# A change to a kernel

A Trainium2 kernel in raw Bass. Each change is traced through the code before it is run; then its result is given, and at the end why.

## The inputs

From the reference program:

~~~python
kernel_name = 'mk_conv_preact_d1_conv_nchw256_d2cb5a'
_drawn_inputs = setup_inputs
def setup_inputs(seed: int = 0):
    np.random.seed(seed)
    _w = jnp.asarray
    def _rec_inputs():
        import jax
        import jax.numpy as jnp
        _gk = jax.random.key(seed)
        x = -0.0003957 + 1 * jax.random.normal(jax.random.fold_in(_gk, 1), (16, 256, 56, 56), jnp.float32)
        return x
    x = _rec_inputs()
    def _L0_conv_setup():
        import jax, jax.numpy as jnp
        import numpy as np
        DIM, K, B, H, W = (256, 7, 16, 56, 56)
        EPS = 1e-05
        def _conv(x, w, pad, groups=1):
            return jax.lax.conv_general_dilated(x, w, window_strides=(1, 1), padding=[(pad, pad), (pad, pad)], dimension_numbers=('NCHW', 'OIHW', 'NCHW'), feature_group_count=groups)
        def _bn(x, g, b, m, v):
            scale = g / jnp.sqrt(v + EPS)
            bias = b - m * scale
            return x * scale[None, :, None, None] + bias[None, :, None, None]
        def _silu(x):
            return x * jax.nn.sigmoid(x)
        key = jax.random.key(seed)
        ks = jax.random.split(key, 12)
        f = lambda k_, shp, s=0.05: jax.random.normal(k_, shp, jnp.float32) * s
        d = {'x': jax.random.normal(ks[0], (B, DIM, H, W), jnp.float32), 'w3': f(ks[1], (DIM, DIM, 3, 3)), 'g1': 1.0 + f(ks[2], (DIM,)), 'b1': f(ks[3], (DIM,)), 'm1': f(ks[4], (DIM,)), 'v1': jax.random.uniform(ks[4], (DIM,), jnp.float32) + 0.5, 'w1': f(ks[5], (DIM, DIM, 1, 1)), 'g2': 1.0 + f(ks[6], (DIM,)), 'b2': f(ks[7], (DIM,)), 'm2': f(ks[8], (DIM,)), 'v2': jax.random.uniform(ks[8], (DIM,), jnp.float32) + 0.5, 'dw7': f(ks[9], (DIM, 1, 7, 7)), 'dwk': f(ks[10], (DIM, 1, K, K)), 'g3': 1.0 + f(ks[11], (DIM,)), 'b3': f(ks[11], (DIM,)), 'm3': f(ks[11], (DIM,)), 'v3': jax.random.uniform(ks[11], (DIM,), jnp.float32) + 0.5}
        return d
    _L0_conv_all = _L0_conv_setup()
    _L0_conv_in = {k: v for k, v in _L0_conv_all.items() if k in ('w3', 'g1', 'b1', 'm1', 'v1', 'w1', 'g2', 'b2', 'm2', 'v2', 'dw7', 'dwk', 'g3', 'b3', 'm3', 'v3', )}
    del _L0_conv_all
    return {
        "x": x,
        "L0_conv_w3": _L0_conv_in["w3"],
        "L0_conv_g1": _L0_conv_in["g1"],
        "L0_conv_b1": _L0_conv_in["b1"],
        "L0_conv_m1": _L0_conv_in["m1"],
        "L0_conv_v1": _L0_conv_in["v1"],
        "L0_conv_w1": _L0_conv_in["w1"],
        "L0_conv_g2": _L0_conv_in["g2"],
        "L0_conv_b2": _L0_conv_in["b2"],
        "L0_conv_m2": _L0_conv_in["m2"],
        "L0_conv_v2": _L0_conv_in["v2"],
        "L0_conv_dw7": _L0_conv_in["dw7"],
        "L0_conv_dwk": _L0_conv_in["dwk"],
        "L0_conv_g3": _L0_conv_in["g3"],
        "L0_conv_b3": _L0_conv_in["b3"],
        "L0_conv_m3": _L0_conv_in["m3"],
        "L0_conv_v3": _L0_conv_in["v3"],
    }
def setup_inputs(seed=0):
    import zlib
    import numpy as np
    out = dict(_drawn_inputs(seed))
    spreads = {}
    factors = {'L0_conv_b1': 3.752,
     'L0_conv_m1': 3.216,
     'L0_conv_g2': 3.666,
     'L0_conv_b2': 3.26,
     'L0_conv_m2': 3.269,
     'L0_conv_b3': 3.17,
     'L0_conv_m3': 3.018}
    for name, (base, spread) in spreads.items():
        noise = np.random.default_rng([zlib.crc32(name.encode()), seed]).standard_normal(out[name].shape)
        drawn = base * np.exp(spread * noise) if base else spread * noise
        out[name] = jnp.asarray(drawn.astype(out[name].dtype))
    for name, factor in factors.items():
        out[name] = (out[name] * factor).astype(out[name].dtype)
    return out
~~~

## The kernel

This version passes the check below. Parts that the changes do not touch are left out, as marked.

~~~python
from contextlib import ExitStack
import numpy as np
import concourse.bass as bass
from concourse import mybir
F32 = mybir.dt.float32
F16 = mybir.dt.float16
ALU = mybir.AluOpType
ACT = mybir.ActivationFunctionType
AXX = mybir.AxisListType.X
P = 128
B, C, H, W = 16, 256, 56, 56
HW = H * W
CT = C // P
GROUP_C = C // 32
GN_EPS = 1e-5
BN_EPS = 1e-5
XS = 32.0
WS = 256.0
K7 = 7
R7 = K7 // 2
STRIPS = 4
SW = W // STRIPS
PITCH = SW + 2 * R7
STRIP_PITCH = (H + R7) * PITCH
REACH = R7 * PITCH + R7
OUT_BLOCKS = -(-((STRIPS - 1) * STRIP_PITCH + PITCH * (H - 1) + SW) // P)
TAP_BLOCKS = 2
assert P + 2 * REACH <= TAP_BLOCKS * P
LEAD = REACH
IN_BLOCKS = OUT_BLOCKS + 1
STRIP = TAP_BLOCKS * P
VEC = STRIP + P
CC = 8
CHUNKS = C // CC
BH = B // 2
IN_BATCHES = -(-IN_BLOCKS // 4)
OUT_BATCHES = -(-OUT_BLOCKS // 4)
KW = 6
WPAD = W + 2
STEP_ROWS = H // 2
X_ROWS = STEP_ROWS + 1
QUADS = STEP_ROWS // 4
N3 = QUADS * W
NT = STEP_ROWS * W
LOW_SIZE = CT * KW * 3 * C + CT * X_ROWS * W
HIGH_SIZE = 4 * CT * NT + 3 * CT * KW * QUADS * WPAD + 2 * N3
def strip_centre():
    return LEAD + P - 1
def build(nc, x, w3, g1, b1, m1, v1, w1, g2, b2, m2, v2, dw7, dwk, g3, b3, m3, v3, ident_d, gmat_d, out):
    root = ExitStack()
    def sb(ctx, name, shape, dt=F32):
        return ctx.enter_context(nc.sbuf_tensor(name, shape, dt))
    def sem(name):
        return root.enter_context(nc.semaphore(name))
    x3 = x.rearrange("b c h w -> b c (h w)")
    out3 = out.rearrange("b c h w -> b c (h w)")
    vec_d = nc.dram_tensor("strip_vectors", [C, 2, VEC], F16, kind="Internal").ap()
    dw_d = nc.dram_tensor("depthwise_out", [B, C, HW], F32, kind="Internal").ap()
    st_d = nc.dram_tensor("gn_stats", [B, C, 2], F32, kind="Internal").ap()
    with root:
        pair = [root.enter_context(nc.psum_tensor(f"pair{i}", [P, 1024], F32)) for i in range(2)]
        bank = [root.enter_context(nc.psum_tensor(f"bank{i}", [P, 512], F32)) for i in (0, 1, 6, 7)]
        bank[2:2] = [pair[i][:, h * 512:(h + 1) * 512] for i in range(2) for h in range(2)]
        mem = Memory()
        mem.ident = sb(root, "ident", [P, P])
        mem.dw_scale = sb(root, "dw_scale", [P, CT])
        mem.scale1 = sb(root, "scale1", [P, CT])
        mem.bias1 = sb(root, "bias1", [P, CT])
        mem.fold3 = sb(root, "fold3", [P, CT])
        mem.bias3 = sb(root, "bias3", [P, CT])
        mem.stp = [sb(root, f"stp{h}", [P, CT, 2]) for h in range(2)]
        mem.mid = sb(root, "mid", [P, 2 * HW + IN_BLOCKS * P])
        mem.low = sb(root, "low", [P, LOW_SIZE])
        mem.high = sb(root, "high", [P, HIGH_SIZE])
        mem.wt, at = view(mem.low, 0, [CT, KW, 3, 2, C], F16)
        mem.X = [view(mem.low, at, [CT, X_ROWS, W])[0], view(mem.mid, 0, [CT, X_ROWS, W])[0]]
        mem.first_loaded = [sem(f"first_image_loaded{h}") for h in range(2)]
        mem.o_stored = [sem(f"depthwise_stored{s}") for s in range(2)]
# ... lines 79 to 82 left out
class Memory:
    pass
def view(region, at, shape, dt=F32):
    n = int(np.prod(shape)) // (1 if dt == F32 else 2)
    flat = region[:, at:at + n]
    if dt != F32:
        flat = flat.bitcast(dt)
    names = "abcdef"[:len(shape)]
    if len(shape) > 1:
        flat = flat.rearrange(f"p ({' '.join(names)}) -> p {' '.join(names)}", **dict(zip(names, shape)))
    return flat, at + n
def half_image(x3, st_d, b, h):
    r = 0 if h == 0 else STEP_ROWS - 1
    rows = x3[bass.ds(b, 1), :, r * W:(r + X_ROWS) * W].rearrange("a (k p) q -> p k (a q)", p=P)
    return rows, st_d[bass.ds(b, 1)].rearrange("a (k p) v -> p k (a v)", p=P)
def wait(eng, sem, value):
    if not isinstance(value, int) or value > 0:
        eng.wait_ge(sem, value)
def depthwise(nc, sb, sem, bank, pair, mem, weights, ident_d, dw7, dwk, x3, vec_d, dw_d, st_d, gmat_d):
    T, BK = bank[0:2], bank[6:8]
    GS = T[0]
    w3, w1, bn1, bn2, bn3 = weights
    ident, dw_scale = mem.ident, mem.dw_scale
    with ExitStack() as ctx:
        gmat = sb(ctx, "gmat", [P, P])
        Xa = [mem.mid[:, s * HW:(s + 1) * HW] for s in range(2)]
        Xp = mem.mid[:, 2 * HW:2 * HW + IN_BLOCKS * P]
        wk, at = view(mem.mid, 0, [CT, KW, 3, C])
        ws, at = view(mem.mid, at, [3, C])
        wh, _ = view(mem.mid, at, [3, C])
        wn, at = view(mem.low, 0, [CT, C, 9])
        wc, at = view(mem.low, at, [CT, C])
        d_shape, s_shape = [2, 2 * CC, IN_BLOCKS * BH], [CC, 2, STRIP]
        d0, at = view(mem.low, at, d_shape, F16)
        s0, _ = view(mem.low, at, s_shape, F16)
        wt = mem.wt
        at, Oc = 0, []
# ... lines 120 to 122 left out
        d1, at = view(mem.high, at, d_shape, F16)
        s1, at = view(mem.high, at, s_shape, F16)
        D, S, Y = [d0, d1], [s0, s1], []
        O, at = view(mem.high, at, [OUT_BLOCKS * P])
# ... lines 127 to 130 left out
        dwa, at = view(mem.high, y_at, [CT, K7 * K7])
        dwb, at = view(mem.high, at, [CT, K7 * K7])
        vec, at = view(mem.high, at, [CT, VEC])
        vech, _ = view(mem.high, at, [CT, 2, VEC], F16)
        dmax, dmin, dinv = (sb(ctx, n, [P, CT]) for n in ("dmax", "dmin", "dinv"))
        pn = sb(ctx, "pn", [P, 3, 4, CT])
        sd, rs, rt, fold = (sb(ctx, n, [P, 3, CT]) for n in ("sd", "rs", "rt", "fold"))
        wmax, wmin, winv = (sb(ctx, n, [P, CT]) for n in ("wmax", "wmin", "winv"))
# ... lines 139 to 144 left out
        one = sb(ctx, "one", [P, 1])
# ... lines 146 to 148 left out
        w_loaded, bn_loaded = sem("w_loaded"), sem("bn_loaded")
        w_step, bn_sqrt = sem("weight_steps"), sem("bn_sqrt")
        wt_full = [sem(f"wt_full{i}") for i in range(2)]
# ... lines 152 to 154 left out
        xp_ready = sem("xp_ready")
        t_full = [sem(f"t_full{i}") for i in range(2)]
        t_high = [sem(f"t_high{i}") for i in range(2)]
        t_low = [sem(f"t_low{i}") for i in range(2)]
        s_loaded = [sem(f"s_loaded{s}") for s in range(2)]
        cv_full = [sem(f"cv_full{i}") for i in range(2)]
        cv_free = [sem(f"cv_free{i}") for i in range(2)]
        bk_full, bk_free, packed = sem("bk_full"), sem("bk_free"), sem("packed")
        o_stored = mem.o_stored
        st_stored = [sem(f"st_stored{s}") for s in range(2)]
        q_pieces, q_aggr, q_gmean = sem("bn_pieces"), sem("bn_aggr"), sem("group_mean")
        q_diff, q_dev, q_gvar = sem("mean_diff"), sem("deviation"), sem("group_var")
        q_var, q_newton = sem("group_var_scaled"), sem("rsqrt_steps")
        q_std, q_rstd = sem("group_std"), sem("group_rstd")
        def chunks(eng, step):
            for n in range(2):
                step(n, 0, n)
            with eng.Fori(1, CHUNKS // 2 - 2) as m:
                step(m * 2, m, 0)
                step(m * 2 + 1, m, 1)
            for n in range(CHUNKS - 4, CHUNKS):
                step(n, n // 2, n % 2)
        def has(n, last):
            return not isinstance(n, int) or n <= last
        def is_step(n, k):
            return isinstance(n, int) and n == k
        def blocks_of(k, count):
            return range(4 * k, min(4 * k + 4, count))
        SLOTS = 2 * CC
        OUT_AT = SLOTS - OUT_BATCHES
        PIECES = 7
        strip_at = [min(STRIPS - 1, (512 * k + 511) // STRIP_PITCH) for k in range(OUT_BATCHES)]
        strip_in = [min(STRIPS - 1, (512 * k + 511 - LEAD + R7) // STRIP_PITCH) for k in range(IN_BATCHES)]
        batch_of = [(s * STRIP_PITCH + (H - 1) * PITCH + SW - 1) // 512 for s in range(STRIPS)]
        BATCHES = [(co, ci, k) for co in range(CT) for k in range(KW) for ci in range(CT)]
        WT_AT = SLOTS - len(BATCHES) // 2
        BN_STEPS = 12
        SCALE_STEPS = BN_STEPS + 8 * CT
        WEIGHT_STEPS = SCALE_STEPS + 11 * CT
        FILTER_STEPS = 11
        block = ctx.enter_context(nc.Block())
        @block.gpsimd
        def _(pool):
            def load_x(n, m, s):
                wait(pool, xp_ready, (n - 1) * STRIPS)
                src = x3[:, bass.ds(n * CC, CC), :].rearrange("b c q -> c b q")
                pool.dma_start(Xa[s], src).then_inc(xa_loaded[s], 16)
            nc.gpsimd.memset(one[:], 1.0).then_inc(s_one, 1)
            ones = one[:].unsqueeze(2).to_broadcast([P, H, SW])
            pool.wait_ge(s_one, 1)
            def pack(n, m, s):
                for k in range(STRIPS):
                    if k == 0:
                        wait(pool, o_stored[s], m * 16)
                    pool.wait_ge(bk_free, n * OUT_BATCHES + batch_of[k] + 1)
                    at = k * STRIP_PITCH
                    src = O[:, at:at + H * PITCH].rearrange("p (y x) -> p y x", x=PITCH)[:, :, 0:SW]
                    dst = Oc[s].rearrange("p (y x) -> p y x", x=W)[:, :, k * SW:(k + 1) * SW]
                    nc.gpsimd.tensor_tensor(dst, src, ones, ALU.mult).then_inc(packed, 1)
            for s in range(2):
                pool.dma_start(Xa[s], x3[:, s * CC:(s + 1) * CC, :].rearrange("b c q -> c b q")
                               ).then_inc(xa_loaded[s], 16)
            nc.gpsimd.memset(Xp, 0.0).then_inc(s_zero, 1)
            for s in range(2):
                load_x(2 + s, 1, s)
            def step(n, m, s):
                if not is_step(n, 0):
                    pack(n - 1, m - 1 + s, 1 - s)
                if has(n, CHUNKS - 5):
                    load_x(n + 4, m + 2, s)
                if is_step(n, CHUNKS - 1):
                    pool.wait_ge(cv_full[1], (CHUNKS - 1) * CC // 2)
                    first_half(0)
            def first_half(h):
                for s in range(2):
                    pool.wait_ge(st_stored[s], 16 * CHUNKS // 2)
                rows, stats = half_image(x3, st_d, 0, h)
                pool.dma_start(mem.X[h].rearrange("p k y x -> p k (y x)"), rows
                               ).then_inc(mem.first_loaded[h], 16)
                pool.dma_start(mem.stp[h][:], stats).then_inc(mem.first_loaded[h], 16)
            chunks(pool, step)
            for i in range(2):
                pool.wait_ge(wt_full[i], len(BATCHES) // 2)
            first_half(1)
            pack(CHUNKS - 1, CHUNKS // 2 - 1, 1)
        @block.sync
        def _(sp):
            with nc.allow_non_contiguous_dma(reason="small"):
                sp.dma_start(dwa, dw7.rearrange("(k p) o y x -> p k (o y x)", p=P)).then_inc(s_dw, 16)
                sp.dma_start(dwb, dwk.rearrange("(k p) o y x -> p k (o y x)", p=P)).then_inc(s_dw, 16)
            sp.dma_start(gmat[:], gmat_d).then_inc(s_const, 16)
            sp.dma_start(ident[:], ident_d).then_inc(s_const, 16)
            sp.wait_ge(s_filter, FILTER_STEPS)
            for k in range(CT):
                sp.dma_start(vec_d[k * P:(k + 1) * P], vech[:, k]).then_inc(s_vec, 16)
            sp.wait_ge(s_vec, 16 * CT)
            def load_strips(n, s):
                v = vec_d[bass.ds(n * CC, CC)]
                src = bass.AP(v.tensor, v.offset, [[1, P], [VEC, CC * 2], [1, STRIP]])
                sp.dma_start(S[s].rearrange("p c z m -> p (c z) m"), src).then_inc(s_loaded[s], 16)
            def store_stats(n, s):
                sp.wait_ge(q_rstd, n + 1)
                dst = st_d[:, bass.ds(n * CC, CC), :].rearrange("b c v -> c b v")
                sp.dma_start(dst, st[s][:]).then_inc(st_stored[s], 16)
            def store_out(n, s):
                sp.wait_ge(packed, n * STRIPS + STRIPS)
                dst = dw_d[:, bass.ds(n * CC, CC), :].rearrange("b c q -> c b q")
                sp.dma_start(dst, Oc[s]).then_inc(o_stored[s], 16)
            for s in range(2):
                load_strips(s, s)
            with nc.allow_non_contiguous_dma(reason="one value per channel"):
                for i, bns in enumerate((bn1, bn2, bn3)):
                    for j, a in enumerate(bns):
                        sp.dma_start(pn[:, i, j, :], a.rearrange("(k p) -> p k", p=P)).then_inc(bn_loaded, 16)
            for s in range(2):
                store_stats(s, s)
            sp.dma_start(wn.rearrange("p k i t -> p k (i t)"),
                         w3.rearrange("(k p) i y x -> p k (i y x)", p=P)).then_inc(w_loaded, 16)
            sp.dma_start(wc, w1.rearrange("(k p) i y x -> p k (i y x)", p=P)).then_inc(w_loaded, 16)
            def step(n, m, s):
                if has(n, CHUNKS - 3):
                    store_stats(n + 2, s)
                    sp.wait_ge(cv_full[1], (n + 1) * (CC // 2))
                    load_strips(n + 2, s)
                if not is_step(n, 0):
                    store_out(n - 1, 1 - s)
            chunks(sp, step)
            store_out(CHUNKS - 1, 1)
            for s in range(2):
                sp.wait_ge(st_stored[s], 16 * CHUNKS // 2)
        @block.tensor
        def _(pe):
            def group_mean(n):
                wait(pe, t_low[0], n * (IN_BATCHES // 2))
                pe.wait_ge(q_aggr, n + 1)
                nc.tensor.matmul(GS[:, 0:1], gmat[:], mv[:, 0:1], start=True, stop=True).then_inc(q_gmean, 1)
            def group_var(n):
                pe.wait_ge(q_dev, n + 1)
                nc.tensor.matmul(GS[:, 1:2], gmat[:], dev[:, 1:2], start=True, stop=True).then_inc(q_gvar, 1)
            def transpose_in(n, k):
                if k == 0:
                    pe.wait_ge(q_var, n + 1)
                if k == 0 or strip_in[k] > strip_in[k - 1]:
                    pe.wait_ge(xp_ready, n * STRIPS + strip_in[k] + 1)
                wait(pe, t_low[k % 2], n * (IN_BATCHES // 2) + k // 2)
                for j, b in enumerate(blocks_of(k, IN_BLOCKS)):
                    last = nc.tensor.transpose(T[k % 2][:, j * P:(j + 1) * P], Xp[:, b * P:(b + 1) * P], ident[:])
                last.then_inc(t_full[k % 2], 1)
            def transpose_out(n, s, k):
                if k == 0:
                    for i in range(2):
                        pe.wait_ge(cv_free[i], (n + 1) * (CC // 2))
                wait(pe, bk_free, n * OUT_BATCHES + k - 1)
                for j, b in enumerate(blocks_of(k, OUT_BLOCKS)):
                    last = nc.tensor.transpose(BK[k % 2][:, j * P:(j + 1) * P], Y[s][:, b, :], ident[:])
                last.then_inc(bk_full, 1)
            def convolve(n, s, c, h):
                if c == 0 and h == 0:
                    for i in range(2):
                        pe.wait_ge(t_low[i], (n + 1) * (IN_BATCHES // 2))
                    pe.wait_ge(s_loaded[s], (n - s) * 8 + 16)
                if h == 0:
                    wait(pe, cv_free[c % 2], n * (CC // 2) + c // 2)
                acc = pair[c % 2][:, h * 512:h * 512 + OUT_BLOCKS * BH]
                for z, (hs, hd) in enumerate(((0, 0), (0, 1), (1, 0))):
# ... lines 320 to 324 left out
                if h == 1:
                    last.then_inc(cv_full[c % 2], 1)
            def weights_batch(n):
                co, ci, k = BATCHES[n]
                if n == 0:
                    pe.wait_ge(w_step, WEIGHT_STEPS)
                pe.wait_ge(t_low[n % 2], CHUNKS * (IN_BATCHES // 2))
                wait(pe, wt_low[n % 2], n // 2)
                for d in range(3):
                    last = nc.tensor.transpose(T[n % 2][:, d * P:(d + 1) * P],
                                               wk[:, co, k, d, ci * P:(ci + 1) * P], ident[:])
                last.then_inc(wt_full[n % 2], 1)
            pe.wait_ge(s_const, 32)
            group_mean(0)
# ... lines 339 to 362 left out
        def _(act):
            def take_high(n, s, k):
                nb = len(blocks_of(k, IN_BLOCKS))
                act.wait_ge(t_full[k % 2], n * (IN_BATCHES // 2) + k // 2 + 1)
                dst = D[s][:, 0, :, 4 * k * BH:(4 * k + nb) * BH].rearrange("p g (k b) -> p k g b", b=BH)
                src = T[k % 2][:, 0:nb * P].rearrange("p (k g b) -> p k g b", g=2 * CC, b=BH)
                nc.scalar.copy(dst, src).then_inc(t_high[k % 2], 1)
            def take_conv(n, s, c):
                act.wait_ge(cv_full[c % 2], n * (CC // 2) + c // 2 + 1)
                dst = Y[s][:, :, c * B:(c + 1) * B].rearrange("p k (h b) -> p h k b", b=BH)
                src = pair[c % 2][:].rearrange("p (h q) -> p h q", h=2)[:, :, 0:OUT_BLOCKS * BH]
                nc.scalar.copy(dst, src.rearrange("p h (k b) -> p h k b", b=BH)).then_inc(cv_free[c % 2], 1)
            def take_out(n, k):
                if k == 0 or strip_at[k] > strip_at[k - 1]:
                    wait(act, packed, n * STRIPS - STRIPS + strip_at[k] + 1)
                act.wait_ge(bk_full, n * OUT_BATCHES + k + 1)
                blocks = blocks_of(k, OUT_BLOCKS)
                dst = O[:, blocks[0] * P:(blocks[-1] + 1) * P].rearrange("p (k m) -> p k m", m=P)
                src = BK[k % 2][:, 0:len(blocks) * P].rearrange("p (k m) -> p k m", m=P)
                nc.scalar.copy(dst, src[:, :, ::-1]).then_inc(bk_free, 1)
            def group_std(n):
                act.wait_ge(q_var, n + 1)
                nc.scalar.activation(std[:], var[:], ACT.Sqrt).then_inc(q_std, 1)
            def weights_high(n):
                co, ci, k = BATCHES[n]
                act.wait_ge(wt_full[n % 2], n // 2 + 1)
                nc.scalar.copy(wt[:, ci, k, :, 0, co * P:(co + 1) * P],
                               T[n % 2][:, 0:3 * P].rearrange("p (d m) -> p d m", m=P)).then_inc(wt_high[n % 2], 1)
            group_std(0)
            for k in range(IN_BATCHES):
                take_high(0, 0, k)
            group_std(1)
            act.wait_ge(w_step, 1)
            nc.scalar.activation(sd[:], pn[:, :, 3, :], ACT.Sqrt).then_inc(bn_sqrt, 1)
            act.wait_ge(s_vec, 16 * CT)
            def step(n, m, s):
                for j in range(SLOTS):
                    if j % 2 == 1:
                        take_conv(n, s, j // 2)
                    if not is_step(n, 0) and j >= OUT_AT:
                        take_out(n - 1, j - OUT_AT)
                    if has(n, CHUNKS - 2) and j < IN_BATCHES:
                        take_high(n + 1, 1 - s, j)
                    if has(n, CHUNKS - 3) and j == 12:
                        group_std(n + 2)
                    if is_step(n, CHUNKS - 1) and j >= WT_AT:
                        for i in range(2):
                            weights_high(2 * (j - WT_AT) + i)
            chunks(act, step)
            for k in range(OUT_BATCHES):
                take_out(CHUNKS - 1, k)
        @block.vector
        def _(dve):
            def stat_piece(n, m, s, k):
                if k == 0:
                    dve.wait_ge(xa_loaded[s], m * 16 + 16)
                size = HW // PIECES
                nc.vector.bn_stats(bn[:, k, :], Xa[s][:, k * size:(k + 1) * size]).then_inc(q_pieces, 1)
            def stat_pieces_done(n):
                dve.wait_ge(q_pieces, (n + 1) * PIECES)
            def stat_aggregate(n):
                nc.vector.bn_aggr(mv[:], bn[:].rearrange("p k v -> p (k v)")).then_inc(q_aggr, 1)
            def stat_deviation(n, m, s):
                dve.wait_ge(q_gmean, n + 1)
                wait(dve, st_stored[s], m * 16)
                wait(dve, xp_ready, n * STRIPS)
                nc.vector.tensor_scalar(neg[:], GS[:, 0:1], -1.0, None, ALU.mult)
                nc.vector.tensor_tensor(dev[:, 0:1], mv[:, 0:1], GS[:, 0:1], ALU.subtract).then_inc(q_diff, 1)
                dve.wait_ge(q_diff, n + 1)
                nc.vector.scalar_tensor_tensor(dev[:, 1:2], dev[:, 0:1], dev[:, 0:1], mv[:, 1:2],
                                               ALU.mult, ALU.add).then_inc(q_dev, 1)
            def stat_variance(n):
                dve.wait_ge(q_gvar, n + 1)
                nc.vector.tensor_scalar(var[:], GS[:, 1:2], GN_EPS, 1.0 / (XS * XS),
                                        ALU.add, ALU.mult).then_inc(q_var, 1)
            def stat_scale(n, s):
                r, t, u = (newton[:, i:i + 1] for i in range(3))
                dve.wait_ge(q_std, n + 1)
                nc.vector.reciprocal(r, std[:]).then_inc(q_newton, 1)
                dve.wait_ge(q_newton, n * 4 + 1)
                nc.vector.scalar_tensor_tensor(t, r, r, var[:], ALU.mult, ALU.mult).then_inc(q_newton, 1)
# ... lines 444 to 449 left out
            def normalise(n, s, k):
                if k == 0 and not is_step(n, 0):
                    dve.wait_ge(t_full[(IN_BATCHES - 1) % 2], n * (IN_BATCHES // 2))
                lo, hi = max(0, k * SW - R7), min(W, (k + 1) * SW + R7)
                skip = lo - (k * SW - R7)
                at = LEAD - R7 + k * STRIP_PITCH
                dst = Xp[:, at:at + H * PITCH].rearrange("p (y x) -> p y x", x=PITCH)[:, :, skip:skip + hi - lo]
                src = Xa[s].rearrange("p (y x) -> p y x", x=W)[:, :, lo:hi]
                nc.vector.tensor_scalar(dst, src, neg[:], st[s][:, 1:2], ALU.add, ALU.mult).then_inc(xp_ready, 1)
            def take_low(n, s, k):
                nb = len(blocks_of(k, IN_BLOCKS))
                dve.wait_ge(t_high[k % 2], n * (IN_BATCHES // 2) + k // 2 + 1)
                high, low = (D[s][:, z, :, 4 * k * BH:(4 * k + nb) * BH].rearrange("p g (k b) -> p k g b", b=BH)
                             for z in range(2))
                src = T[k % 2][:, 0:nb * P].rearrange("p (k g b) -> p k g b", g=2 * CC, b=BH)
                nc.vector.tensor_tensor(low, src, high, ALU.subtract).then_inc(t_low[k % 2], 1)
            def prepare_filters():
                done = 0
                def link(ins, hold=True):
                    nonlocal done
                    ins.then_inc(s_filter, 1)
                    done += 1
                    if hold:
                        dve.wait_ge(s_filter, done)
                link(nc.vector.memset(vec, 0.0), False)
                dve.wait_ge(s_dw, 32)
# ... lines 476 to 493 left out
            def link(ins, hold=True):
                nonlocal done
                ins.then_inc(w_step, 1)
                done += 1
                if hold:
                    dve.wait_ge(w_step, done)
            def bn_variance():
                dve.wait_ge(bn_loaded, 16 * 12)
                link(ts(pn[:, :, 3, :], pn[:, :, 3, :], BN_EPS, None, ALU.add), False)
            def prepare_bn():
                var = pn[:, :, 3, :]
                dve.wait_ge(bn_sqrt, 1)
                link(v.reciprocal(rs[:], sd[:]))
                link(tt(rt[:], rs[:], rs[:], ALU.mult))
                link(tt(rt[:], rt[:], var, ALU.mult))
                link(ts(rt[:], rt[:], -0.5, 1.5, ALU.mult, ALU.add))
                link(tt(rs[:], rs[:], rt[:], ALU.mult))
                link(tt(fold[:], rs[:], pn[:, :, 0, :], ALU.mult))
                link(tt(pn[:, :, 2, :], pn[:, :, 2, :], fold[:], ALU.mult))
                link(tt(pn[:, :, 1, :], pn[:, :, 1, :], pn[:, :, 2, :], ALU.subtract))
                link(tt(mem.bias1[:], pn[:, 0, 1, :], pn[:, 1, 1, :], ALU.add), False)
                link(v.tensor_copy(mem.bias3[:], pn[:, 2, 1, :]), False)
                link(v.tensor_copy(mem.fold3[:], fold[:, 2, :]), False)
                assert done == BN_STEPS
            def scale_weights(k):
                if k == 0:
                    dve.wait_ge(w_loaded, 32)
                link(ts(wn[:, k], wn[:, k], fold[:, 0, k:k + 1], None, ALU.mult))
                link(stt(wn[:, k, :, 4], wc[:, k], fold[:, 1, k:k + 1], wn[:, k, :, 4], ALU.mult, ALU.add))
                flat = wn[:, k].rearrange("p i t -> p (i t)")
                one = slice(k, k + 1)
                link(v.tensor_reduce(wmax[:, one], flat, AXX, ALU.max), False)
                link(v.tensor_reduce(wmin[:, one], flat, AXX, ALU.min))
                link(stt(wmax[:, one], wmin[:, one], -1.0, wmax[:, one], ALU.mult, ALU.max))
                link(ts(wmax[:, one], wmax[:, one], 1e-30, None, ALU.max))
                link(ts(mem.scale1[:, one], wmax[:, one], 1.0 / (WS * XS), None, ALU.mult), False)
                link(v.reciprocal(winv[:, one], wmax[:, one]))
                assert done == BN_STEPS + 8 * (k + 1)
            def transform_weights(k):
                if k == 0:
                    dve.wait_ge(t_full[(IN_BATCHES - 1) % 2], CHUNKS * (IN_BATCHES // 2))
                one = slice(k, k + 1)
                taps = wn[:, k].rearrange("p i (y x) -> p y x i", x=3)
                link(ts(wk[:, k, 5], taps[:, 2], winv[:, one], WS, ALU.mult, ALU.mult), False)
                link(ts(wk[:, k, 0], taps[:, 0], winv[:, one], WS / 4, ALU.mult, ALU.mult), False)
                link(ts(wh, taps[:, 1], winv[:, one], WS / 6, ALU.mult, ALU.mult))
                link(ts(ws, wk[:, k, 5], -1.0 / 6, None, ALU.mult))
                link(stt(ws, wk[:, k, 0], -4.0 / 6, ws, ALU.mult, ALU.add))
                link(tt(wk[:, k, 1], ws, wh, ALU.subtract), False)
                link(tt(wk[:, k, 2], ws, wh, ALU.add))
                link(ts(ws, wk[:, k, 5], 1.0 / 6, None, ALU.mult))
                link(stt(ws, wk[:, k, 0], 1.0 / 6, ws, ALU.mult, ALU.add))
                link(stt(wk[:, k, 3], wh, 0.5, ws, ALU.mult, ALU.add), False)
                link(stt(wk[:, k, 4], wh, -0.5, ws, ALU.mult, ALU.add))
                assert done == SCALE_STEPS + 11 * (k + 1)
            def weights_low(n):
                co, ci, k = BATCHES[n]
                dve.wait_ge(wt_high[n % 2], n // 2 + 1)
                dst = wt[:, ci, k, :, :, co * P:(co + 1) * P]
                nc.vector.tensor_tensor(dst[:, :, 1], T[n % 2][:, 0:3 * P].rearrange("p (d m) -> p d m", m=P),
                                        dst[:, :, 0], ALU.subtract).then_inc(wt_low[n % 2], 1)
            prepare_filters()
            for k in range(PIECES):
# ... lines 557 to 578 left out
            def step(n, m, s):
# ... lines 580 to 593 left out
                            stat_scale(n + 2, s)
                            for k in range(STRIPS):
                                normalise(n + 2, s, k)
                    if is_step(n, CHUNKS - 1) and j >= WT_AT:
                        for i in range(2):
                            weights_low(2 * (j - WT_AT) + i)
                if is_step(n, 0):
                    prepare_bn()
                if is_step(n, CHUNKS - 4) or is_step(n, CHUNKS - 3):
                    scale_weights(n - CHUNKS + 4)
                if is_step(n, CHUNKS - 2):
                    for k in range(CT):
                        transform_weights(k)
            chunks(dve, step)
def dense(nc, sb, sem, bank, mem, x3, dw_d, st_d, out3):
    ctx = ExitStack()
    with ctx:
        wt, stp = mem.wt, mem.stp
        dw_scale, scale1, bias1, fold3, bias3 = mem.dw_scale, mem.scale1, mem.bias1, mem.fold3, mem.bias3
        X = mem.X
        at, xn, tmp, small = CT * X_ROWS * W, [], [], []
# ... lines 615 to 623 left out
        at, dwt, xr, y, rep, U, Uf = 0, [], [], [], [], [], []
# ... lines 625 to 650 left out
        ORDER = (1, 2, 3, 4, 0, 5)
        HALVES = 2
        PER = KW // HALVES
        T_STEPS = 6
        def slot_bank(g, i):
            return bank[(g * KW + i) % 8]
        def images(eng, image):
            image(0, True)
            with eng.Fori(1, B - 1) as b:
                image(b, True)
            image(B - 1, False)
        def previous(b, h, c):
            if c == 1:
                return b * 2 + h, h, b, 0
            if isinstance(b, int) and b == 0 and h == 0:
                return None
            return b * 2 + h - 1, 1 - h, (b if h else b - 1), 1
        block = ctx.enter_context(nc.Block())
        @block.sync
        def _(sp):
            def load_x(b, h):
                rows, stats = half_image(x3, st_d, b, h)
                sp.dma_start(X[h].rearrange("p k y x -> p k (y x)"), rows).then_inc(x_loaded[h], 16)
                sp.dma_start(stp[h][:], stats).then_inc(x_loaded[h], 16)
            def load_tile(b, h, c):
                k = b * 2 + h
                wait(sp, z_ready[c], k)
                src = dw_d[bass.ds(b, 1), c * P:(c + 1) * P, h * NT:(h + 1) * NT]
                sp.dma_start(dwt[c][:], src.rearrange("a p q -> p (a q)")).then_inc(dwt_loaded[c], 16)
                wait(sp, sum_ready[c], k)
                src = x3[bass.ds(b, 1), c * P:(c + 1) * P, h * NT:(h + 1) * NT]
                sp.dma_start(xr[c][:], src.rearrange("a p q -> p (a q)")).then_inc(xr_loaded[c], 16)
            def store(k, h, b, c):
                sp.wait_ge(sum_ready[c], k + 1)
                dst = out3[bass.ds(b, 1), c * P:(c + 1) * P, h * NT:(h + 1) * NT]
                sp.dma_start(dst.rearrange("a p q -> p (a q)"), rep[c][:]).then_inc(out_stored[c], 16)
            def image(b, more):
                for h in range(2):
                    if more:
                        for c in range(CT):
                            sp.wait_ge(xn_ready[c], b * 2 + h + 1)
                        load_x(b + 1, h)
                    for c in range(CT):
                        load_tile(b, h, c)
                        if before := previous(b, h, c):
                            store(*before)
            for s in range(2):
                sp.wait_ge(mem.o_stored[s], 16 * CHUNKS // 2)
            images(sp, image)
            store(2 * B - 1, 1, B - 1, 1)
            for c in range(CT):
                sp.wait_ge(out_stored[c], 16 * 2 * B)
        @block.gpsimd
        def _(pool):
            def add_residual(k, h, b, c):
                pool.wait_ge(f_ready[c], k + 1)
                pool.wait_ge(xr_loaded[c], k * 16 + 16)
                nc.gpsimd.tensor_tensor(rep[c][:], rep[c][:], xr[c][:], ALU.add).then_inc(sum_ready[c], 1)
            for c in range(CT):
                nc.gpsimd.memset(xn[c][:, 0:STEP_ROWS + 3:STEP_ROWS + 2, :], 0.0).then_inc(pad_zero, 1)
                nc.gpsimd.memset(xn[c][:, 1:X_ROWS + 1, 0:WPAD:WPAD - 1], 0.0).then_inc(pad_zero, 1)
            def image(b, more):
                for h in range(2):
                    for c in range(CT):
                        if before := previous(b, h, c):
                            add_residual(*before)
            images(pool, image)
            add_residual(2 * B - 1, 1, B - 1, 1)
        @block.tensor
        def _(pe):
            def image(b, more):
                for h in range(2):
                    start = isinstance(b, int) and b == 0 and h == 0
                    for c in range(CT):
                        pe.wait_ge(u_low[c], 1 if start else (b * 2 + h + 1) * HALVES)
                    for c in range(CT):
                        g = h * CT + c
                        for i, k in enumerate(ORDER):
                            if start and c == 0 and i == 2:
                                for ci in range(CT):
                                    pe.wait_ge(u_low[ci], HALVES)
                            j, back = (i - 2, 1) if i >= 2 else (i + 4, 2)
                            if j == KW - 1:
                                wait(pe, y_ready[(g - back) % CT], b * 2 + (g - back) // CT + 1)
                            else:
                                wait(pe, free[ORDER[j]], b * 4 + g - back + 1)
                            acc = slot_bank(g, i)[:, 0:N3]
                            n = 0
                            for ci in range(CT):
                                for dx in range(3):
                                    for zw, zx in ((0, 0), (0, 1), (1, 0)):
                                        last = nc.tensor.matmul(
                                            acc, wt[:, ci, k, dx, zw, c * P:(c + 1) * P],
                                            U[h][:, zx, ci, k, :, dx:dx + W],
                                            start=(n == 0), stop=(n == 9 * CT - 1))
                                        n += 1
                            last.then_inc(full[k], 1)
            images(pe, image)
        @block.scalar
        def _(act):
            def normalise(b, h, c):
                if c == 0:
                    first = isinstance(b, int) and b == 0
                    act.wait_ge(mem.first_loaded[h] if first else x_loaded[h], 32 if first else b * 32)
                wait(act, u_ready[c], (b * 2 + h) * HALVES)
                nc.scalar.activation(xn[c][:, 1:X_ROWS + 1, 1:W + 1], X[h][:, c], ACT.Identity,
                                     bias=stp[h][:, c, 0:1], scale=stp[h][:, c, 1:2]).then_inc(xn_ready[c], 1)
            def take_high(k, h, c, half):
                act.wait_ge(u_ready[c], k * HALVES + half + 1)
                wait(act, full[ORDER[-1]], k * CT - CT)
                ks = slice(half * PER, (half + 1) * PER)
                nc.scalar.copy(U[h][:, 0, c, ks].rearrange("p k y x -> p (k y x)"),
                               Uf[c][:, ks].rearrange("p k y x -> p (k y x)")).then_inc(u_high[c], 1)
            def take_product(b, h, c, i):
                k = ORDER[i]
                act.wait_ge(full[k], b * 4 + h * CT + c + 1)
                wait(act, y_ready[c], b * 2 + h)
                nc.scalar.copy(first[c][i // 2][:].rearrange("p y x -> p (y x)"),
                               slot_bank(h * CT + c, i)[:, 0:N3]).then_inc(free[k], 1)
            def activate_first(k, h, b, c):
                act.wait_ge(y_ready[c], k + 1)
                wait(act, out_stored[c], k * 16)
                nc.scalar.activation(rep[c][:], y[c][:].rearrange("p q r x -> p (q r x)"), ACT.Silu,
                                     bias=bias1[:, c:c + 1], scale=scale1[:, c:c + 1]).then_inc(rep_ready[c], 1)
            def activate_last(k, h, b, c):
                act.wait_ge(z_ready[c], k + 1)
                nc.scalar.activation(rep[c][:], rep[c][:], ACT.Silu, bias=bias3[:, c:c + 1],
                                     scale=fold3[:, c:c + 1]).then_inc(f_ready[c], 1)
            for c in range(CT):
                normalise(0, 0, c)
            for half in range(HALVES):
                for c in range(CT):
                    take_high(0, 0, c, half)
            for c in range(CT):
                normalise(0, 1, c)
            def image(b, more):
                for h in range(2):
                    for c in range(CT):
                        before = previous(b, h, c)
                        if before:
                            activate_first(*before)
                        take_product(b, h, c, 0)
                        if more or h == 0:
                            take_high(b * 2 + h + 1, 1 - h, c, 0)
                        if before:
                            activate_last(*before)
                        take_product(b, h, c, 2)
                        if more or h == 0:
                            take_high(b * 2 + h + 1, 1 - h, c, 1)
                        if more:
                            normalise(b + 1, h, c)
            images(act, image)
            activate_first(2 * B - 1, 1, B - 1, 1)
            activate_last(2 * B - 1, 1, B - 1, 1)
# ... lines 805 to 836 left out
            def take_low(k, h, c, half):
                dve.wait_ge(u_high[c], k * HALVES + half + 1)
                ks = slice(half * PER, (half + 1) * PER)
                high, low = (U[h][:, z, c, ks].rearrange("p k y x -> p (k y x)") for z in range(2))
                nc.vector.tensor_tensor(low, Uf[c][:, ks].rearrange("p k y x -> p (k y x)"), high,
                                        ALU.subtract).then_inc(u_low[c], 1)
            def product(h, c, i):
                return slot_bank(h * CT + c, i)[:, 0:N3].rearrange("p (y x) -> p y x", x=W)
# ... lines 845 to 854 left out
            def rows(b, h, c):
                (p, r), (q, s) = (x[:] for x in sums), (x[:] for x in diffs)
                dve.wait_ge(free[ORDER[3]], b * 4 + h * CT + c + 1)
                wait(dve, rep_ready[c], b * 2 + h)
                stt = nc.vector.scalar_tensor_tensor
                nc.vector.tensor_tensor(y[c][:, :, 0], p, r, ALU.add).then_inc(y_part[c], 1)
                stt(y[c][:, :, 3], s, 8.0, q, ALU.mult, ALU.add).then_inc(y_part[c], 1)
                stt(y[c][:, :, 1], s, 2.0, q, ALU.mult, ALU.add)
                stt(y[c][:, :, 2], r, 4.0, p, ALU.mult, ALU.add)
# ... lines 864 to 872 left out
            def add_depthwise(k, h, b, c):
                dve.wait_ge(rep_ready[c], k + 1)
                dve.wait_ge(dwt_loaded[c], k * 16 + 16)
                nc.vector.scalar_tensor_tensor(rep[c], dwt[c], dw_scale[:, c:c + 1], rep[c], ALU.mult, ALU.add
                                               ).then_inc(z_ready[c], 1)
# ... lines 878 to 903 left out
_NAMES = ["x"] + ["L0_conv_" + n for n in ("w3", "g1", "b1", "m1", "v1", "w1", "g2", "b2", "m2", "v2",
                                           "dw7", "dwk", "g3", "b3", "m3", "v3")]
def kernel(**inputs):
# ... lines 907 to 917 left out
    for name in _NAMES + list(consts):
        a = _np.ascontiguousarray(inputs[name] if name in inputs else consts[name])
        arrays[f"in_{name}"] = a
        args.append(nc.dram_tensor(f"in_{name}", a.shape, _mybir.dt.from_np(a.dtype), kind="ExternalInput").ap())
    args.append(nc.dram_tensor("out_0", (B, C, H, W), F32, kind="ExternalOutput").ap())
# ... lines 923 to 926 left out
~~~

## The check

Each version is built for the chip and then run in the instruction-level simulator with its race detector on. The run must end, and the outputs must be finite and agree with the reference within bounds. A version can fail by a data race, a semaphore race, a deadlock, NaN or inf, wrong values, a read of memory that it has not written, or a refusal by the build. The simulator fills memory that was never written with NaN and refuses most reads of bytes that still belong to an earlier tile.

## Change 1, to the kernel above

~~~diff
--- before.py
+++ after.py
@@ -107,9 +107,10 @@
         gmat = sb(ctx, "gmat", [P, P])
         Xa = [mem.mid[:, s * HW:(s + 1) * HW] for s in range(2)]
         Xp = mem.mid[:, 2 * HW:2 * HW + IN_BLOCKS * P]
-        wk, at = view(mem.mid, 0, [CT, KW, 3, C])
-        ws, at = view(mem.mid, at, [3, C])
-        wh, _ = view(mem.mid, at, [3, C])
+        ws, at = view(mem.mid, 0, [3, C])
+        wh, at = view(mem.mid, at, [3, C])
+        wk, _ = view(mem.mid, at, [CT, KW, 3, C])
+        assert at + KW * 3 * C <= 2 * HW
         wn, at = view(mem.low, 0, [CT, C, 9])
         wc, at = view(mem.low, at, [CT, C])
         d_shape, s_shape = [2, 2 * CC, IN_BLOCKS * BH], [CC, 2, STRIP]
@@ -159,7 +160,8 @@
         s_loaded = [sem(f"s_loaded{s}") for s in range(2)]
         cv_full = [sem(f"cv_full{i}") for i in range(2)]
         cv_free = [sem(f"cv_free{i}") for i in range(2)]
-        bk_full, bk_free, packed = sem("bk_full"), sem("bk_free"), sem("packed")
+        bk_full, bk_free = sem("bk_full"), sem("bk_free")
+        packed, last_packed = sem("packed"), sem("last_packed")
         o_stored = mem.o_stored
         st_stored = [sem(f"st_stored{s}") for s in range(2)]
         q_pieces, q_aggr, q_gmean = sem("bn_pieces"), sem("bn_aggr"), sem("group_mean")
@@ -189,8 +191,7 @@
         BATCHES = [(co, ci, k) for co in range(CT) for k in range(KW) for ci in range(CT)]
         WT_AT = SLOTS - len(BATCHES) // 2
         BN_STEPS = 12
-        SCALE_STEPS = BN_STEPS + 8 * CT
-        WEIGHT_STEPS = SCALE_STEPS + 11 * CT
+        WEIGHT_STEPS = BN_STEPS + (8 + 11) * CT
         FILTER_STEPS = 11
         block = ctx.enter_context(nc.Block())
         @block.gpsimd
@@ -222,21 +223,7 @@
                     pack(n - 1, m - 1 + s, 1 - s)
                 if has(n, CHUNKS - 5):
                     load_x(n + 4, m + 2, s)
-                if is_step(n, CHUNKS - 1):
-                    pool.wait_ge(cv_full[1], (CHUNKS - 1) * CC // 2)
-                    first_half(0)
-            def first_half(h):
-                for s in range(2):
-                    pool.wait_ge(st_stored[s], 16 * CHUNKS // 2)
-                rows, stats = half_image(x3, st_d, 0, h)
-                pool.dma_start(mem.X[h].rearrange("p k y x -> p k (y x)"), rows
-                               ).then_inc(mem.first_loaded[h], 16)
-                pool.dma_start(mem.stp[h][:], stats).then_inc(mem.first_loaded[h], 16)
             chunks(pool, step)
-            for i in range(2):
-                pool.wait_ge(wt_full[i], len(BATCHES) // 2)
-            first_half(1)
-            pack(CHUNKS - 1, CHUNKS // 2 - 1, 1)
         @block.sync
         def _(sp):
             with nc.allow_non_contiguous_dma(reason="small"):
@@ -257,7 +244,10 @@
                 dst = st_d[:, bass.ds(n * CC, CC), :].rearrange("b c v -> c b v")
                 sp.dma_start(dst, st[s][:]).then_inc(st_stored[s], 16)
             def store_out(n, s):
-                sp.wait_ge(packed, n * STRIPS + STRIPS)
+                if is_step(n, CHUNKS - 1):
+                    sp.wait_ge(last_packed, STRIPS)
+                else:
+                    sp.wait_ge(packed, n * STRIPS + STRIPS)
                 dst = dw_d[:, bass.ds(n * CC, CC), :].rearrange("b c q -> c b q")
                 sp.dma_start(dst, Oc[s]).then_inc(o_stored[s], 16)
             for s in range(2):
@@ -278,10 +268,20 @@
                     load_strips(n + 2, s)
                 if not is_step(n, 0):
                     store_out(n - 1, 1 - s)
+            def first_half(h):
+                rows, stats = half_image(x3, st_d, 0, h)
+                sp.dma_start(mem.X[h].rearrange("p k y x -> p k (y x)"), rows
+                             ).then_inc(mem.first_loaded[h], 16)
+                sp.dma_start(mem.stp[h][:], stats).then_inc(mem.first_loaded[h], 16)
             chunks(sp, step)
-            store_out(CHUNKS - 1, 1)
+            sp.wait_ge(cv_full[1], (CHUNKS - 1) * CC // 2)
             for s in range(2):
                 sp.wait_ge(st_stored[s], 16 * CHUNKS // 2)
+            first_half(0)
+            for i in range(2):
+                sp.wait_ge(wt_full[i], len(BATCHES) // 2)
+            first_half(1)
+            store_out(CHUNKS - 1, 1)
         @block.tensor
         def _(pe):
             def group_mean(n):
@@ -515,37 +515,42 @@
                 link(v.tensor_copy(mem.bias3[:], pn[:, 2, 1, :]), False)
                 link(v.tensor_copy(mem.fold3[:], fold[:, 2, :]), False)
                 assert done == BN_STEPS
-            def scale_weights(k):
-                if k == 0:
-                    dve.wait_ge(w_loaded, 32)
-                link(ts(wn[:, k], wn[:, k], fold[:, 0, k:k + 1], None, ALU.mult))
-                link(stt(wn[:, k, :, 4], wc[:, k], fold[:, 1, k:k + 1], wn[:, k, :, 4], ALU.mult, ALU.add))
+            def scale_weights(k, part):
                 flat = wn[:, k].rearrange("p i t -> p (i t)")
                 one = slice(k, k + 1)
-                link(v.tensor_reduce(wmax[:, one], flat, AXX, ALU.max), False)
-                link(v.tensor_reduce(wmin[:, one], flat, AXX, ALU.min))
-                link(stt(wmax[:, one], wmin[:, one], -1.0, wmax[:, one], ALU.mult, ALU.max))
-                link(ts(wmax[:, one], wmax[:, one], 1e-30, None, ALU.max))
-                link(ts(mem.scale1[:, one], wmax[:, one], 1.0 / (WS * XS), None, ALU.mult), False)
-                link(v.reciprocal(winv[:, one], wmax[:, one]))
-                assert done == BN_STEPS + 8 * (k + 1)
-            def transform_weights(k):
-                if k == 0:
-                    dve.wait_ge(t_full[(IN_BATCHES - 1) % 2], CHUNKS * (IN_BATCHES // 2))
+                if part == 0:
+                    dve.wait_ge(w_loaded, 32)
+                    link(ts(wn[:, k], wn[:, k], fold[:, 0, k:k + 1], None, ALU.mult))
+                    link(stt(wn[:, k, :, 4], wc[:, k], fold[:, 1, k:k + 1], wn[:, k, :, 4], ALU.mult, ALU.add))
+                if part == 1:
+                    link(v.tensor_reduce(wmax[:, one], flat, AXX, ALU.max), False)
+                if part == 2:
+                    link(v.tensor_reduce(wmin[:, one], flat, AXX, ALU.min))
+                    link(stt(wmax[:, one], wmin[:, one], -1.0, wmax[:, one], ALU.mult, ALU.max))
+                    link(ts(wmax[:, one], wmax[:, one], 1e-30, None, ALU.max))
+                    link(ts(mem.scale1[:, one], wmax[:, one], 1.0 / (WS * XS), None, ALU.mult), False)
+                    link(v.reciprocal(winv[:, one], wmax[:, one]))
+            def transform_weights(k, part):
                 one = slice(k, k + 1)
                 taps = wn[:, k].rearrange("p i (y x) -> p y x i", x=3)
-                link(ts(wk[:, k, 5], taps[:, 2], winv[:, one], WS, ALU.mult, ALU.mult), False)
-                link(ts(wk[:, k, 0], taps[:, 0], winv[:, one], WS / 4, ALU.mult, ALU.mult), False)
-                link(ts(wh, taps[:, 1], winv[:, one], WS / 6, ALU.mult, ALU.mult))
-                link(ts(ws, wk[:, k, 5], -1.0 / 6, None, ALU.mult))
-                link(stt(ws, wk[:, k, 0], -4.0 / 6, ws, ALU.mult, ALU.add))
-                link(tt(wk[:, k, 1], ws, wh, ALU.subtract), False)
-                link(tt(wk[:, k, 2], ws, wh, ALU.add))
-                link(ts(ws, wk[:, k, 5], 1.0 / 6, None, ALU.mult))
-                link(stt(ws, wk[:, k, 0], 1.0 / 6, ws, ALU.mult, ALU.add))
-                link(stt(wk[:, k, 3], wh, 0.5, ws, ALU.mult, ALU.add), False)
-                link(stt(wk[:, k, 4], wh, -0.5, ws, ALU.mult, ALU.add))
-                assert done == SCALE_STEPS + 11 * (k + 1)
+                if k == 0 and part == 0:
+                    dve.wait_ge(xp_ready, CHUNKS * STRIPS)
+                if part == 0:
+                    link(ts(wk[:, k, 5], taps[:, 2], winv[:, one], WS, ALU.mult, ALU.mult), False)
+                    link(ts(wk[:, k, 0], taps[:, 0], winv[:, one], WS / 4, ALU.mult, ALU.mult), False)
+                if part == 1:
+                    link(ts(wh, taps[:, 1], winv[:, one], WS / 6, ALU.mult, ALU.mult))
+                    link(ts(ws, wk[:, k, 5], -1.0 / 6, None, ALU.mult))
+                if part == 2:
+                    link(stt(ws, wk[:, k, 0], -4.0 / 6, ws, ALU.mult, ALU.add))
+                    link(tt(wk[:, k, 1], ws, wh, ALU.subtract), False)
+                    link(tt(wk[:, k, 2], ws, wh, ALU.add))
+                if part == 3:
+                    link(ts(ws, wk[:, k, 5], 1.0 / 6, None, ALU.mult))
+                    link(stt(ws, wk[:, k, 0], 1.0 / 6, ws, ALU.mult, ALU.add))
+                if part == 4:
+                    link(stt(wk[:, k, 3], wh, 0.5, ws, ALU.mult, ALU.add), False)
+                    link(stt(wk[:, k, 4], wh, -0.5, ws, ALU.mult, ALU.add))
             def weights_low(n):
                 co, ci, k = BATCHES[n]
                 dve.wait_ge(wt_high[n % 2], n // 2 + 1)
@@ -597,14 +602,38 @@
                     if is_step(n, CHUNKS - 1) and j >= WT_AT:
                         for i in range(2):
                             weights_low(2 * (j - WT_AT) + i)
+                    if is_step(n, CHUNKS - 4) and j == 8:
+                        scale_weights(1, 0)
+                    if is_step(n, CHUNKS - 3) and j == 8:
+                        scale_weights(0, 2)
+                    if is_step(n, CHUNKS - 2):
+                        if j % 2 == 0 and j < 10:
+                            transform_weights(0, j // 2)
+                        if j == 9:
+                            scale_weights(1, 2)
+                        if j == 10:
+                            dve.wait_ge(t_full[(IN_BATCHES - 1) % 2], CHUNKS * (IN_BATCHES // 2))
+                            for part in range(5):
+                                transform_weights(1, part)
+                            assert done == WEIGHT_STEPS
                 if is_step(n, 0):
                     prepare_bn()
-                if is_step(n, CHUNKS - 4) or is_step(n, CHUNKS - 3):
-                    scale_weights(n - CHUNKS + 4)
-                if is_step(n, CHUNKS - 2):
-                    for k in range(CT):
-                        transform_weights(k)
+                if is_step(n, 1):
+                    scale_weights(0, 0)
+                if is_step(n, CHUNKS - 4):
+                    scale_weights(0, 1)
+                if is_step(n, CHUNKS - 3):
+                    scale_weights(1, 1)
             chunks(dve, step)
+            for k in range(STRIPS):
+                if k == 0:
+                    dve.wait_ge(packed, (CHUNKS - 1) * STRIPS)
+                    dve.wait_ge(o_stored[1], (CHUNKS // 2 - 1) * 16)
+                dve.wait_ge(bk_free, (CHUNKS - 1) * OUT_BATCHES + batch_of[k] + 1)
+                at = k * STRIP_PITCH
+                nc.vector.tensor_copy(Oc[1].rearrange("p (y x) -> p y x", x=W)[:, :, k * SW:(k + 1) * SW],
+                                      O[:, at:at + H * PITCH].rearrange("p (y x) -> p y x", x=PITCH)[:, :, 0:SW]
+                                      ).then_inc(last_packed, 1)
 def dense(nc, sb, sem, bank, mem, x3, dw_d, st_d, out3):
     ctx = ExitStack()
     with ctx:
~~~

### Trace

1. The diff, hunk by hunk.
 - Views of `mem.mid`: `ws` and `wh` move to the front, and `wk` follows, with an assert.
 - `packed` keeps its name, and `last_packed` is new.
 - `WEIGHT_STEPS` is written without `SCALE_STEPS`.
 - gpsimd loses both `first_half` calls and the last `pack`.
 - sync: `store_out` of chunk 31 waits on `last_packed`, and both `first_half` loads now run after `chunks(sp, step)`.
 - vector: `scale_weights` and `transform_weights` are split into parts with new call places, and a closing loop copies `O` into `Oc[1]`.

2. Sizes.
 - `HW` = 3136, `STRIP_PITCH` = 1180, `OUT_BLOCKS` = 37, `IN_BLOCKS` = 38, both batch counts are 10, `CHUNKS` = 32.
 - In `mid`, `Xa[0]` is 0..3136, `Xa[1]` is 3136..6272 and `Xp` is 6272..11136 floats.
 - New views: `ws` 0..768, `wh` 768..1536, `wk` 1536..10752. The half `wk[:, 0]` is 1536..6144 and `wk[:, 1]` is 6144..10752.
 - The assert reads 1536 + 4608 = 6144 <= 6272, which holds, and the whole stays inside 11136.

3. Does the early transform of k = 0 overwrite live `Xa`?
 - It runs in step 30 at j = 0, 2, 4, 6, 8, after `dve.wait_ge(xp_ready, CHUNKS * STRIPS)`, which is 128.
 - The four increments of each `normalise` make 128 only when chunk 31 is normalised. That call sits in step 29 as `normalise(n + 2, s, k)`, so the same queue has already issued it and the wait can be met.
 - The last loads are `load_x(n + 4, ...)` with n <= 27. Their completion precedes `bn_stats` through `xa_loaded`, and the statistics precede the normalise.
 - `ws`, `wh` and `wk[:, 0]` end at 6144, below `Xp`, so pending transposes of `Xp` are untouched.

4. Does k = 1 overwrite `Xp` before PE has read it?
 - At j == 10 of step 30 the code waits `t_full[1]` for 32 * 5 = 160, which is batch 9 of chunk 31. The TensorE page of the Trainium skill states that matmuls complete in program order, so batch 8 on `T[0]` is done too.
 - DVE must not block PE there. Batch 9 needs `t_low[1]` for batch 7, and the ten `take_low` calls belong to this step. The step's body is partly left out, so the exact j is not visible. ACT's `j < IN_BATCHES` puts its half at j = 0..9, and the old wait stood at the end of the same step.

5. The order of the weight parts.
 - k = 0: `(0, 0)` after step 1, `(0, 1)` after step 28, `(0, 2)` at step 29, j = 8. `winv[:, 0]` is held before step 30.
 - k = 1: `(1, 0)` at step 28, j = 8, `(1, 1)` after step 29, `(1, 2)` at step 30, j = 9, before j = 10.
 - The max reduce is issued with `False`. The following min link waits for the running `done`, which counts it, before the `stt` reads `wmax`.
 - `fold` exists after `prepare_bn` at the end of step 0. `w_loaded` >= 32 needs only sync's prologue, whose waits are the first two `q_rstd` values. Step 1 does not hold that up.
 - All these steps are Python integers in `chunks`: 0, 1 and 28..31 are unrolled. None of the links falls inside the `Fori`, so `done` grows in issue order.

6. Do the split links still sum to `WEIGHT_STEPS` = 12 + 38 = 50?
 - Scale: 2 + 1 + 5 = 8 for each k. Transform: 2, 2, 3, 2, 2 = 11 for each k, with the hunk's length of 42 lines agreeing.
 - Thus `assert done == WEIGHT_STEPS` holds after k = 1, and PE's `pe.wait_ge(w_step, WEIGHT_STEPS)` is reachable.
 - Data order: part 1's held `wh` link covers the unheld `wk5` and `wk0` of part 0. In part 2 the unheld subtract and the held add cover both readers of `ws` before part 3 rewrites it. Part 4 ends held, so k = 1 can reuse `wh`.

7. Is `wn` safe while held so long? It occupies `low` 0..4608 with `wc` to 5120, and `d0` begins at 5120. `wt` (0..9216) is written by `weights_high`, after `wt_full`, which follows `w_step` 50. Every read of `wn` is finished by then.

8. `first_half(0)` on sync writes `low` 9216..12464, over `d0` (5120..9984) and `s0` (9984..12032).
 - `sp.wait_ge(cv_full[1], 124)` equals 31 chunks times 4, so chunk 30, the last user of slot 0, has been convolved. Writers of `d0` and the load of `s0` precede that convolution.
 - `st_stored` >= 256 on both semaphores covers the read of `st_d`, a count which only the full set of sixteen stores meets.

9. `first_half(1)` writes `mid` 0..3248, over `ws`, `wh` and part of `wk[:, 0]`. Both `wt_full` at 12 mean all 24 batches have been transposed, and PE had waited for every DVE link. These waits moved together with the load, so none was lost. SP may issue such plain copies, and both have contiguous last dims.

10. The last pack on DVE.
 - Its source strips wait `bk_free` >= 310 + `batch_of[k]` + 1, with `batch_of` = 2, 4, 6, 9, so 313, 315, 317, 320. The total available is 320.
 - The destination `Oc[1]` was last filled by `pack(29)` and read by its store. `packed` >= 124 covers the first, and `o_stored[1]` >= 15 * 16 = 240 covers the second.
 - Both operands are fp32 in SBUF. A copy replaces a product with ones, so the values are equal.
 - `take_out(31)` needs `packed` at most 124, which gpsimd still reaches with `pack(30)` in its step 31.

11. Is there a cycle at the end? Sync's step 31 stores chunk 30, then waits on PE, then on `wt_full`, then on `last_packed` >= 4. DVE needs store 29, issued in sync's step 30. PE and ACT need nothing that sync issues after its step 31. The chain is open.

12. Hand-over to `dense`: ACT waits `first_loaded` for 32, the sum of two loads of 16. Sync waits `o_stored` at 256 for each slot before its loads. `store_out(31)` may outlive the block, as its placement before allowed. `Oc` starts at `high` 0, where `dense` starts `dwt`, whose loads follow that wait. The remaining views there are left out.

13. The forecast is a pass. The riskiest new access is the write of `ws`, `wh` and `wk[:, 0]` over `Xa` in step 30. The line `dve.wait_ge(xp_ready, CHUNKS * STRIPS)` closes it, along with the assert that keeps this half below `Xp`. The remaining doubt rests on the left-out body of `step` and the layout of `high`.

Verdict before the run: it passes the check (chance of passing: 80 in 100).

### Result

The version passed the check.

## Why change 1 passed

A near version failed with a data race:

~~~text
RaceCondition: Single-core race (core 0)
WRITE(mid) without proper synchronization with prior op READ(mid) which is DVE instruction #1014, but this WRITE is only synchronized with DVE instructions through #1013.
Prior Instruction I-3481 : DVE TensorScalarPtr out=[dt.float32@mid_set+7512:[[11136, 128], [1, 1120]]] in=[dt.float32@mid_set+3147:[[11136, 128], [56, 56], [1, 20]], dt.float32@neg_set:[[1, 128], [1, 1]], dt.float32@st1_set+1:[[2, 128], [1, 1]]] op0=AluOpType.add reverse0=False op1=AluOpType.mult reverse1=False apply_transpose=False is_tensor_scalar_addr=False is_scalar_tensor_tensor=False is_tensor_tensor_scan=False negate_second_output=False  update:S[xp_ready]++1
[cut]
~~~

From that version to this one:

~~~diff
--- before.py
+++ after.py
@@ -161,5 +161,6 @@
         cv_full = [sem(f"cv_full{i}") for i in range(2)]
         cv_free = [sem(f"cv_free{i}") for i in range(2)]
-        bk_full, bk_free, packed = sem("bk_full"), sem("bk_free"), sem("packed")
+        bk_full, bk_free = sem("bk_full"), sem("bk_free")
+        packed, last_packed = sem("packed"), sem("last_packed")
         o_stored = mem.o_stored
         st_stored = [sem(f"st_stored{s}") for s in range(2)]
@@ -244,5 +245,8 @@
                 sp.dma_start(dst, st[s][:]).then_inc(st_stored[s], 16)
             def store_out(n, s):
-                sp.wait_ge(packed, n * STRIPS + STRIPS)
+                if is_step(n, CHUNKS - 1):
+                    sp.wait_ge(last_packed, STRIPS)
+                else:
+                    sp.wait_ge(packed, n * STRIPS + STRIPS)
                 dst = dw_d[:, bass.ds(n * CC, CC), :].rearrange("b c q -> c b q")
                 sp.dma_start(dst, Oc[s]).then_inc(o_stored[s], 16)
@@ -530,4 +534,6 @@
                 one = slice(k, k + 1)
                 taps = wn[:, k].rearrange("p i (y x) -> p y x i", x=3)
+                if k == 0 and part == 0:
+                    dve.wait_ge(xp_ready, CHUNKS * STRIPS)
                 if part == 0:
                     link(ts(wk[:, k, 5], taps[:, 2], winv[:, one], WS, ALU.mult, ALU.mult), False)
@@ -622,4 +628,5 @@
             for k in range(STRIPS):
                 if k == 0:
+                    dve.wait_ge(packed, (CHUNKS - 1) * STRIPS)
                     dve.wait_ge(o_stored[1], (CHUNKS // 2 - 1) * 16)
                 dve.wait_ge(bk_free, (CHUNKS - 1) * OUT_BATCHES + batch_of[k] + 1)
@@ -627,5 +634,5 @@
                 nc.vector.tensor_copy(Oc[1].rearrange("p (y x) -> p y x", x=W)[:, :, k * SW:(k + 1) * SW],
                                       O[:, at:at + H * PITCH].rearrange("p (y x) -> p y x", x=PITCH)[:, :, 0:SW]
-                                      ).then_inc(packed, 1)
+                                      ).then_inc(last_packed, 1)
 def dense(nc, sb, sem, bank, mem, x3, dw_d, st_d, out3):
     ctx = ExitStack()
~~~

The weakest place is the k = 0 transform, moved from the end of step 30 up to its j = 0 to 8, where `wk[:, 0]` (floats 1536 to 6144 of `mid`) lies over both `Xa` slots. The DVE `normalise` of chunk 31 reads `Xa[1]`. Issue order on DVE does not protect the write; the semaphore does. The skill's Vector page counts a same-engine read-after-write as needing one, and the message shows the checker applying the rule to a write after a read.

The near version lacked `dve.wait_ge(xp_ready, CHUNKS * STRIPS)`. Its message names the prior read: input at 3147 = 3136 + 11 and output at 7512 = 6272 + 60 + 1180, so strip k = 1 of slot 1, with `st1`. The write is cut off; likely it is `wk[:, 0, 5]` at 5376 to 6144, inside that read's span of 3147 to 6246. Being ordered only through #1013 fits strip 0: batch 0 of chunk 31 needs only `strip_in[0]` = 0.

The added wait asks for 32 * 4 = 128, so all four strips have finished. In the kernel before the change, a `t_full` wait for 160 stood before the first transform and implied this, since PE had waited on every strip. The half `wk[:, 1]` still has that wait.

On a chip. No chip run of this version is shown, and a pass in the simulator leaves that open.

The trace in hindsight. The forecast was right. Step 3 decided it: it asked whether the early transform hits live `Xa` and closed it with the 128 wait, the line whose absence the near run shows. Step 2's layout holds on recount. Step 5 is incomplete where it gives the first two `q_rstd` values as the waits of sync's prologue: `s_filter` and `s_vec` are waited on there too, though `prepare_filters` and sync's own stores meet both, so its conclusion stands. Step 6's "2, 2, 3, 2, 2 = 11" holds on the printed lines: part 1 shows two links, and that hunk prints 42 new lines, as its header says. The pass agrees, as `assert done == WEIGHT_STEPS` would meet 48, not 50, with one link fewer for each k. Step 4 rested on the left-out body of `step`, and step 12 on left-out views; the simulator's pass settles those doubts for the check.

To carry over. When a change moves a write over a reused buffer ahead of the wait that used to cover it, find that buffer's last reader, on the same engine too, and check that a semaphore wait counts that reader's final increment or implies it, as the `t_full` wait did, or that an explicit drain covers it.
